# A change to a kernel

A Trainium2 kernel in Tile. Each change is traced through the code before it is run; then its result is given, and at the end why.

## The inputs

From the reference program:

~~~python
kernel_name = 'mk_seq_postln_d1_jaxref_r8_d91f28'
~~~

The reference program's inputs, by name, type and shape:

~~~text
L0_attn_x: float32 [8, 512, 256]
L0_attn_w_qkv: float32 [256, 768]
L0_attn_w_out: float32 [256, 256]
L0_ffn_gate_w: float32 [16, 256]
L0_ffn_gate_b: float32 [16]
L0_ffn_w1: float32 [16, 176, 256]
L0_ffn_b1: float32 [16, 176]
L0_ffn_w2: float32 [16, 256, 176]
L0_ffn_b2: float32 [16, 256]
L0_ffn_w3: float32 [16, 176, 256]
L0_ffn_b3: float32 [16, 176]
L0_ffn_ws1: float32 [352, 256]
L0_ffn_bs1: float32 [352]
L0_ffn_ws2: float32 [256, 352]
L0_ffn_bs2: float32 [256]
L0_ffn_ws3: float32 [352, 256]
L0_ffn_bs3: float32 [352]
~~~

## The kernel

This version passes the check below.

~~~python
from contextlib import ExitStack
import concourse.bass as bass
import concourse.tile as tile
from concourse import mybir
from concourse.bass import ds, ts
from concourse.masks import make_causal_mask, make_identity
from concourse._compat import with_exitstack
F32 = mybir.dt.float32
I32 = mybir.dt.int32
AF = mybir.ActivationFunctionType
ALU = mybir.AluOpType
AX = mybir.AxisListType
ET = mybir.EngineType
PSUM = bass.MemoryType.PSUM
DRAM = bass.MemoryType.DRAM
P = 128
NEG = -1.0e30
BIG = 3.4e38
EPS = 1e-05
HD = 16
TOP_K = 6
NOWHERE = 1 << 20
GROUPS = (2, 4, 2)
SWAP = [(i + HD) % 32 for i in range(32)]
@with_exitstack
def attn_moe_postln_kernel(
    ctx: ExitStack,
    tc: tile.TileContext,
    x: bass.AP,
    w_qkv: bass.AP,
    w_out: bass.AP,
    gate_w: bass.AP,
    gate_b: bass.AP,
    w1: bass.AP,
    w3: bass.AP,
    w2: bass.AP,
    b1: bass.AP,
    b3: bass.AP,
    b2: bass.AP,
    out: bass.AP,
):
    nc = tc.nc
    B, S, D = x.shape
    NT = S // P
    ND = D // P
    E = gate_w.shape[1]
    EH = w1.shape[1] // (E + 2)
    HC = EH // 2
    HR = E * EH
    HS = 2 * EH
    WE = 2 * 2 * EH + 2 * D
    NH = (HR + HS + P - 1) // P
    NHS = NH - HR // P
    assert D == 2 * P and S == 512 and HR % P == 0 and sum(GROUPS) == B
    def rows(j):
        return min(P, HS - j * P)
    const = ctx.enter_context(tc.tile_pool(name="const", bufs=1))
    one = ctx.enter_context(tc.tile_pool(name="one", bufs=1))
    two = ctx.enter_context(tc.tile_pool(name="two", bufs=2))
    three = ctx.enter_context(tc.tile_pool(name="three", bufs=3))
    four = ctx.enter_context(tc.tile_pool(name="four", bufs=4))
    eight = ctx.enter_context(tc.tile_pool(name="eight", bufs=8))
    ten = ctx.enter_context(tc.tile_pool(name="ten", bufs=8))
    dram = ctx.enter_context(tc.tile_pool(name="dram", bufs=1, space=DRAM))
    ps_s = ctx.enter_context(tc.tile_pool(name="ps_s", bufs=4, space=PSUM))
    ps_o = ctx.enter_context(tc.tile_pool(name="ps_o", bufs=1, space=PSUM))
    ps = ctx.enter_context(tc.tile_pool(name="ps", bufs=3, space=PSUM))
    xts = {}
    def load_x(b):
        t = two.tile([P, NT, E + D], F32, tag="x", name=f"x_{b}")
        nc.sync.dma_start(out=t[:, :, E:], in_=x[b].rearrange("(t p) d -> p t d", p=P))
        xts[b] = t
    load_x(0)
    wqkv_sb = const.tile([P, ND, 3 * D], F32, name="wqkv_sb")
    nc.scalar.dma_start(out=wqkv_sb, in_=w_qkv.rearrange("(c p) n -> p c n", p=P))
    wout_sb = const.tile([P, ND, D], F32, name="wout_sb")
    nc.sync.dma_start(out=wout_sb, in_=w_out.rearrange("(c p) n -> p c n", p=P))
    gw_sb = const.tile([P, ND, E], F32, name="gw_sb")
    nc.sync.dma_start(out=gw_sb, in_=gate_w.rearrange("(c p) n -> p c n", p=P))
    gb_sb = const.tile([P, E], F32, name="gb_sb")
    nc.sync.dma_start(out=gb_sb, in_=gate_b.partition_broadcast(P))
    b1_sb = const.tile([P, NH], F32, name="b1_sb")
    nc.sync.dma_start(out=b1_sb, in_=b1)
    b3_sb = const.tile([P, NH], F32, name="b3_sb")
    nc.sync.dma_start(out=b3_sb, in_=b3)
    ws13_sb = const.tile([P, ND, 2 * HS], F32, name="ws13_sb")
    for i, w in enumerate((w1, w3)):
        nc.sync.dma_start(
            out=ws13_sb[:, :, ts(i, HS)], in_=w[:, HR:].rearrange("(c p) n -> p c n", p=P)
        )
    ws2_sb = const.tile([P, NHS, D], F32, name="ws2_sb")
    for j in range(NHS):
        r0 = HR + j * P
        nc.sync.dma_start(out=ws2_sb[: rows(j), j, :], in_=w2[r0 : r0 + rows(j), :])
    LAST = rows(NHS - 1)
    assert LAST < P and HC < P
    nc.sync.dma_start(out=ws2_sb[LAST : LAST + 1, NHS - 1, :], in_=b2[E : E + 1, :])
    load_x(1)
    we_sb = const.tile([P, E * WE], F32, name="we_sb")
    wev = we_sb.rearrange("p (e n) -> p e n", e=E)
    for c in range(ND):
        for i, w in enumerate((w1, w3)):
            nc.sync.dma_start(
                out=wev[:, :, (2 * c + i) * EH : (2 * c + i + 1) * EH],
                in_=w[ts(c, P), :HR].rearrange("p (e n) -> p e n", e=E),
            )
    for c in range(2):
        nc.sync.dma_start(
            out=wev[:HC, :, 4 * EH + c * D : 4 * EH + (c + 1) * D],
            in_=w2[:HR, :].rearrange("(e c p) d -> c p e d", c=2, p=HC)[c],
        )
    nc.sync.dma_start(
        out=wev[HC : HC + 1, :, 4 * EH + D :], in_=b2[:E, :].unsqueeze(0)
    )
    ident = const.tile([P, P], F32, name="ident")
    make_identity(nc, ident)
    none = const.tile([P, E + S], F32, name="none")
    mask = none[:, E:]
    nc.gpsimd.memset(mask[:, : S - P], 0.0)
    nc.vector.memset(none[:, :E].bitcast(I32), NOWHERE)
    make_causal_mask(nc, mask[:, S - P :], NEG)
    par = const.tile([P, 2], F32, name="par")
    nc.vector.tensor_reduce(
        par, ident.rearrange("p (g s i) -> p s g i", s=2, i=HD), AX.XY, ALU.add
    )
    lower = const.tile([P, E, E], F32, name="lower")
    nc.gpsimd.memset(lower, 1.0)
    nc.gpsimd.affine_select(
        out=lower,
        in_=lower,
        pattern=[[1, E], [-1, E]],
        compare_op=ALU.is_gt,
        fill=0.0,
        base=0,
        channel_multiplier=0,
    )
    ones = const.tile([P, P], F32, name="ones")
    nc.gpsimd.memset(ones, 1.0)
    before = const.tile([P, P], F32, name="before")
    nc.gpsimd.affine_select(
        out=before,
        in_=ones,
        pattern=[[1, P]],
        compare_op=ALU.is_gt,
        fill=0.0,
        base=0,
        channel_multiplier=-1,
    )
    kio = const.tile([P, TOP_K], F32, name="kio")
    nc.gpsimd.iota(
        kio, [[1, TOP_K]], base=0, channel_multiplier=0, allow_small_or_imprecise_dtypes=True
    )
    eio = const.tile([P, E], F32, name="eio")
    nc.gpsimd.iota(
        eio, [[1, E]], base=0, channel_multiplier=0, allow_small_or_imprecise_dtypes=True
    )
    pio = const.tile([P, 1], F32, name="pio")
    nc.gpsimd.iota(
        pio, [[0, 1]], base=0, channel_multiplier=1, allow_small_or_imprecise_dtypes=True
    )
    pio6 = const.tile([P, 1], F32, name="pio6")
    nc.gpsimd.iota(
        pio6, [[0, 1]], base=0, channel_multiplier=TOP_K, allow_small_or_imprecise_dtypes=True
    )
    tio = const.tile([P, NT * max(GROUPS)], F32, name="tio")
    nc.gpsimd.iota(
        tio,
        [[P, NT * max(GROUPS)]],
        base=0,
        channel_multiplier=0,
        allow_small_or_imprecise_dtypes=True,
    )
    nhalf = const.tile([P, 1], F32, name="nhalf")
    nc.gpsimd.memset(nhalf, -0.5)
    hbs1 = const.tile([P, NHS], F32, name="hbs1")
    nc.vector.tensor_scalar_mul(hbs1, b1_sb[:, HR // P :], 0.5)
    bs3_sb = b3_sb[:, HR // P :]
    v2 = const.tile([P, NT, 8, 3, HD], F32, name="v2")
    nc.gpsimd.memset(v2, 1.0)
    hTs = []
    for i in range(2):
        t = const.tile([P, 2, P], F32, tag=f"hT{i}", name=f"hT{i}")
        nc.gpsimd.memset(t, 1.0)
        hTs.append(t)
    sh_last = const.tile([P, S], F32, name="sh_last")
    nc.gpsimd.memset(sh_last, 1.0)
    flats = dram.tile([2, HR], F32, tag="flats", name="flats")
    shift = dram.tile([E, 2 * EH], F32, tag="shift", name="shift")
    def shifts():
        for i, b_sb in enumerate((b1_sb, b3_sb)):
            pt = ps.tile([HR // P, P], F32, tag="ps", name=f"bt_{i}")
            nc.tensor.transpose(pt, b_sb[:, : HR // P], ident)
            bt = two.tile([HR // P, P], F32, tag="xgT", name=f"bts_{i}")
            nc.vector.tensor_copy(bt, pt)
            nc.sync.dma_start(out=flats[i].rearrange("(j p) -> j p", p=P), in_=bt)
        lack = ten.tile([E, 2, EH], F32, tag="eT", name="lack")
        nc.sync.dma_start(out=lack, in_=flats.rearrange("i (e n) -> e i n", e=E))
        for c in range(ND):
            have = four.tile([E, 2, EH], F32, tag="yg", name=f"have_{c}")
            for i, w in enumerate((w1, w3)):
                nc.sync.dma_start(
                    out=have[:, i, :],
                    in_=w[(c + 1) * P - 1, :HR].rearrange("(e n) -> e n", e=E),
                )
            nc.vector.tensor_sub(lack, lack, have)
        nc.vector.tensor_scalar_mul(lack, lack, 0.5)
        nc.sync.dma_start(out=shift, in_=lack.rearrange("e i n -> e (i n)"))
    def shift_weights(e):
        c = four.tile([P, 2 * EH], F32, tag="yg", name=f"shift_{e}")
        nc.sync.dma_start(out=c, in_=shift[e].partition_broadcast(P))
        w = wev[:, e, : 4 * EH].rearrange("p (c n) -> p c n", c=ND)
        nc.vector.tensor_add(w, w, c.unsqueeze(1).to_broadcast([P, ND, 2 * EH]))
    def moments(xt, nm):
        st = four.tile([P, nc.vector.BN_STATS_DIM], F32, tag="st", name=f"st_{nm}")
        nc.vector.bn_stats(st, xt)
        mv = four.tile([P, nc.vector.BN_AGGR_DIM], F32, tag="mv", name=f"mv_{nm}")
        nc.vector.bn_aggr(mv, st)
        rstd = four.tile([P, 1], F32, tag="rstd", name=f"rstd_{nm}")
        nc.vector.tensor_scalar_add(mv[:, 1:2], mv[:, 1:2], EPS)
        nc.gpsimd.tensor_tensor(rstd, mv[:, 1:2], nhalf, ALU.pow)
        return mv, rstd
    def scale(xt, mv, rstd):
        nc.vector.tensor_scalar(xt, xt, mv[:, 0:1], rstd, ALU.subtract, ALU.mult)
    class Group:
        pass
    groups, group_of = [], {}
    for g, n in enumerate(GROUPS):
        o = Group()
        o.g = g
        o.batches = list(range(sum(GROUPS[:g]), sum(GROUPS[: g + 1])))
        o.cap = n * S + P
        o.tiles = n * S * TOP_K // P + E - 1
        assert o.tiles <= P
        o.xs = dram.tile([(E * o.cap) + E * P, E + D], F32, tag=f"xs{g}", name=f"xs_{g}")
        o.ys = dram.tile([n * S * TOP_K, D], F32, tag=f"ys{g}", name=f"ys_{g}")
        o.acc = dram.tile([n * S, D], F32, tag=f"acc{g}", name=f"acc_{g}")
        o.count = None
        o.scatters = []
        groups.append(o)
        for b in o.batches:
            group_of[b] = o
    x1Ts, kept = {}, {}
    clock = {"now": 0}
    due = {}
    def later(n, fn):
        due.setdefault(clock["now"] + n, ([], []))[n > 1].append(fn)
    vals = []
    for i in range(2):
        t = const.tile([P, 3, E], F32, tag=f"vals{i}", name=f"vals{i}")
        nc.gpsimd.tensor_copy(t[:, 1, :], eio)
        vals.append(t)
    def attention(b):
        grp = group_of[b]
        st = {}
        def transpose_x():
            xT = st["xT"] = one.tile([P, ND, S], F32, tag="xT", name=f"xT_{b}")
            for c in range(ND):
                tp = ps.tile([P, S], F32, tag="ps", name=f"xp_{b}_{c}")
                for t in range(NT):
                    nc.tensor.transpose(tp[:, ts(t, P)], xts[b][:, t, E + c * P : E + (c + 1) * P], ident)
                nc.scalar.copy(xT[:, c, :], tp)
        def project_qk(m):
            xT = st["xT"]
            if m == 0:
                st["qT"] = one.tile([P, ND, 2, S], F32, tag="qT", name=f"qT_{b}")
                st["kT"] = one.tile([P, ND, S], F32, tag="kT", name=f"kT_{b}")
            qT, kT = st["qT"], st["kT"]
            for w in range(2):
                pr = ps.tile([P, S], F32, tag="ps", name=f"qk_{b}_{m}_{w}")
                for c in range(ND):
                    nc.tensor.matmul(
                        pr,
                        lhsT=wqkv_sb[:, c, w * D + m * P : w * D + (m + 1) * P],
                        rhs=xT[:, c, :],
                        start=(c == 0),
                        stop=(c == ND - 1),
                    )
                if w == 0:
                    for i in range(2):
                        nc.vector.tensor_scalar_mul(qT[:, m, i, :], pr, par[:, i : i + 1])
                else:
                    nc.scalar.copy(kT[:, m, :], pr)
        def project_v():
            xT = st["xT"]
            for t in range(NT):
                pv = ps.tile([P, D], F32, tag="ps", name=f"v_{b}_{t}")
                for c in range(ND):
                    nc.tensor.matmul(
                        pv,
                        lhsT=xT[:, c, ts(t, P)],
                        rhs=wqkv_sb[:, c, 2 * D : 3 * D],
                        start=(c == 0),
                        stop=(c == ND - 1),
                    )
                (nc.scalar.copy if t % 2 else nc.vector.tensor_copy)(
                    v2[:, t, :, ::2, :], pv.rearrange("p (g s i) -> p g s i", s=2, i=HD)
                )
        def scores(q, m, s):
            n = (q + 1) * P
            qT, kT = st["qT"], st["kT"]
            es = []
            nb = four.tile([P, 4], F32, tag="nb", name=f"nb_{b}_{q}_{m}_{s}")
            scs = []
            for r in range(4):
                sc = ps_s.tile([P, S], F32, tag="sc", name=f"sc_{b}_{q}_{m}_{s}_{r}")
                nc.tensor.matmul(
                    sc[:, :n],
                    lhsT=qT[ts(r, 32), m, s, ts(q, P)],
                    rhs=kT[ts(r, 32), m, :n],
                    start=True,
                    stop=True,
                )
                scs.append(sc)
            for r in range(4):
                e = eight.tile([P, S], F32, tag="e", name=f"e_{b}_{q}_{m}_{s}_{r}")
                nc.vector.tensor_tensor_reduce(
                    out=e[:, :n],
                    in0=scs[r][:, :n],
                    in1=mask[:, S - n :],
                    scale=-0.25,
                    scalar=BIG,
                    op0=ALU.add,
                    op1=ALU.min,
                    accum_out=nb[:, r : r + 1],
                )
                nc.gpsimd.tensor_scalar(
                    e[:, :n], e[:, :n], -1.0, nb[:, r : r + 1], ALU.mult, ALU.add
                )
                es.append(e)
            return es
        def turn_weights(q, m, s, es):
            eTs = []
            for k in range(q + 1):
                tp = ps.tile([P, S], F32, tag="ps", name=f"tp_{b}_{q}_{m}_{s}_{k}")
                for r in range(4):
                    nc.tensor.transpose(tp[:, ts(r, P)], es[r][:, ts(k, P)], ident)
                eT = ten.tile([P, S], F32, tag="eT", name=f"eT_{b}_{q}_{m}_{s}_{k}")
                nc.scalar.activation(eT, tp, AF.Exp)
                eTs.append(eT)
            return eTs
        def weighted_v(q, m, s, eTs, po):
            for k in range(q + 1):
                for r in range(4):
                    nc.tensor.matmul(
                        po[ts(r, 32), m, s, :],
                        lhsT=v2[:, k, 4 * m + r, s : s + 2, :].rearrange("p h i -> p (h i)"),
                        rhs=eTs[k][:, ts(r, P)],
                        start=(k == 0),
                        stop=(k == q),
                    )
        def normalize(q, m, po, aT):
            nm = f"{b}_{q}_{m}"
            po = po[:, m]
            t = []
            for i in range(2):
                a = two.tile([P, P], F32, tag=f"t{i}", name=f"t{i}_{nm}")
                nc.scalar.mul(a, po[:, i, :], par[:, 1:2])
                t.append(a)
            later(1, lambda: divide(nm, m, po, t, aT))
        def divide(nm, m, po, t, aT):
            den = two.tile([P, P], F32, tag="den", name=f"den_{nm}")
            nc.vector.scalar_tensor_tensor(
                t[0], po[:, 1, :], par[:, 0:1], t[0], ALU.mult, ALU.add
            )
            nc.vector.stream_shuffle(den, t[0], SWAP)
            nc.vector.reciprocal(den, den)
            nc.vector.scalar_tensor_tensor(
                t[1], po[:, 0, :], par[:, 0:1], t[1], ALU.mult, ALU.add
            )
            nc.vector.tensor_mul(aT[:, m, :], t[1], den)
        def finish_tokens(t, aT):
            pr = ps.tile([P, D], F32, tag="ps", name=f"pr_{b}_{t}")
            for c in range(ND):
                nc.tensor.matmul(
                    pr,
                    lhsT=aT[:, c, :],
                    rhs=wout_sb[:, c, :],
                    start=(c == 0),
                    stop=(c == ND - 1),
                )
            xt = xts[b]
            nc.vector.tensor_add(xt[:, t, E:], pr, xt[:, t, E:])
            mv, rstd = moments(xt[:, t, E:], f"a_{b}_{t}")
            later(1, lambda: scale(xt[:, t, E:], mv, rstd))
        def transpose_tokens(t):
            tp = ps.tile([P, ND, P], F32, tag="ps", name=f"x1p_{b}_{t}")
            for c in range(ND):
                nc.tensor.transpose(tp[:, c, :], xts[b][:, t, E + c * P : E + (c + 1) * P], ident)
            if t == 0:
                x1Ts[b] = one.tile([P, ND, S], F32, tag="x1T", name=f"x1T_{b}")
            nc.scalar.copy(x1Ts[b][:, :, ts(t, P)], tp)
        def gate(t):
            pl = ps.tile([P, E], F32, tag="ps", name=f"pl_{b}_{t}")
            for c in range(ND):
                nc.tensor.matmul(
                    pl,
                    lhsT=x1Ts[b][:, c, ts(t, P)],
                    rhs=gw_sb[:, c, :],
                    start=(c == 0),
                    stop=(c == ND - 1),
                )
            nm = f"{b}_{t}"
            shp = [P, E]
            nmx = two.tile([P, 1], F32, tag="nmx", name=f"nmx_{nm}")
            nc.vector.tensor_reduce(nmx, pl, AX.X, ALU.max, negate=True)
            ex = two.tile(shp, F32, tag="ex", name=f"ex_{nm}")
            sm = two.tile([P, 1], F32, tag="sm", name=f"sm_{nm}")
            nc.scalar.activation(ex, pl, AF.Exp, bias=nmx[:, 0:1], accum_out=sm[:, 0:1])
            later(1, lambda: compare(t, ex, sm))
        def compare(t, ex, sm):
            nm = f"{b}_{t}"
            shp = [P, E]
            nc.vector.reciprocal(sm, sm)
            v = vals[t % 2]
            pb = v[:, 2, :]
            nc.vector.tensor_scalar_mul(pb, ex, sm[:, 0:1])
            bi = two.tile(shp, F32, tag="bi", name=f"bi_{nm}")
            nc.vector.tensor_add(bi, pb, gb_sb)
            shp2 = [P, E, E]
            bj = bi.unsqueeze(1).to_broadcast(shp2)
            bii = bi.unsqueeze(2).to_broadcast(shp2)
            gt = one.tile(shp2, F32, tag="ohc", name=f"gt_{nm}")
            eq = one.tile(shp2, F32, tag="all3", name=f"eq_{nm}")
            nc.vector.tensor_tensor(gt, bj, bii, ALU.is_gt)
            nc.vector.tensor_tensor(eq, bj, bii, ALU.is_equal)
            nc.gpsimd.tensor_mul(eq, eq, lower)
            nc.gpsimd.tensor_add(gt, gt, eq)
            later(1, lambda: choose(t, gt))
        def choose(t, gt):
            nm = f"{b}_{t}"
            shp = [P, E]
            rank = two.tile(shp, F32, tag="rank", name=f"rank_{nm}")
            nc.vector.tensor_reduce(rank, gt, AX.X, ALU.add)
            sel = two.tile(shp, F32, tag="sel", name=f"sel_{nm}")
            nc.vector.tensor_scalar(sel, rank, TOP_K - 0.5, None, ALU.is_lt)
            st["gate", t] = rank, sel
        def place(t):
            nm = f"{b}_{t}"
            rank, sel = st.pop(("gate", t))
            v = vals[t % 2]
            cnt = ps.tile([P, 2, E], F32, tag="ps", name=f"cnt_{nm}")
            for i, w in enumerate((before, ones)):
                nc.tensor.matmul(cnt[:, i, :], lhsT=w, rhs=sel, start=True, stop=True)
            run = four.tile([P, E], F32, tag="run", name=f"run_{nm}")
            if grp.count is None:
                nc.vector.tensor_copy(v[:, 0, :], cnt[:, 0, :])
                nc.vector.tensor_copy(run, cnt[:, 1, :])
            else:
                nc.vector.tensor_add(v[:, 0, :], cnt[:, 0, :], grp.count)
                nc.vector.tensor_add(run, cnt[:, 1, :], grp.count)
            grp.count = run
            first = ((b - grp.batches[0]) * S + t * P) * TOP_K
            nc.vector.tensor_scalar(
                xts[b][:, t, :E].bitcast(I32), rank, pio6[:, 0:1], float(first), ALU.add, ALU.add
            )
            oh = two.tile([P, TOP_K, E], F32, tag="oh", name=f"oh_{nm}")
            nc.vector.tensor_tensor(
                oh,
                rank.unsqueeze(1).to_broadcast([P, TOP_K, E]),
                kio.unsqueeze(2).to_broadcast([P, TOP_K, E]),
                ALU.is_equal,
            )
            shp3 = [P, TOP_K, 3, E]
            all3 = one.tile(shp3, F32, tag="all3", name=f"all3_{nm}")
            nc.gpsimd.tensor_mul(
                all3, oh.unsqueeze(2).to_broadcast(shp3), v.unsqueeze(1).to_broadcast(shp3)
            )
            later(1, lambda: keep(t, all3))
        def keep(t, all3):
            nm = f"{b}_{t}"
            kp = two.tile([P, 3, TOP_K], F32, tag="kp", name=f"kp_{nm}")
            nc.vector.tensor_reduce(kp.rearrange("p i k -> p k i"), all3, AX.X, ALU.add)
            if t == 0:
                kept[b] = eight.tile([P, NT, TOP_K], F32, tag="kept", name=f"kept_{b}")
            nc.vector.tensor_copy(kept[b][:, t], kp[:, 2])
            idi = two.tile([P, TOP_K], I32, tag="idi", name=f"idi_{nm}")
            nc.vector.scalar_tensor_tensor(
                idi, kp[:, 1], float(grp.cap), kp[:, 0], ALU.mult, ALU.add
            )
            st["idi", t] = idi
        def send(t, k0):
            idi = st["idi", t]
            for k in (k0, k0 + 1):
                d = nc.gpsimd.indirect_dma_start(
                    out=grp.xs,
                    out_offset=bass.IndirectOffsetOnAxis(ap=idi[:, k : k + 1], axis=0),
                    in_=xts[b][:, t, :],
                    in_offset=None,
                )
                key = f"scatter_{grp.g}"
                tc.declare_no_dep(
                    d.ins, group=key, reason="scatters of a group write disjoint slots"
                )
                tc.add_to_no_dep_group(key, d.ins)
        steps = [(q, m, s) for q in range(NT) for m in range(ND) for s in range(2)]
        done = {}
        def front(i):
            if i < len(steps):
                done[i] = scores(*steps[i])
        def back(i):
            add_up(i)
            if 1 <= i <= len(steps):
                done[i - 1] = turn_weights(*steps[i - 1], done[i - 1])
        def add_up(i):
            if not 0 <= i - 2 < len(steps):
                return
            q, m, s = steps[i - 2]
            if (m, s) == (0, 0):
                done["po"] = ps_o.tile([P, ND, 2, P], F32, tag="po", name=f"po_{b}_{q}")
                done["aT"] = one.tile([P, ND, P], F32, tag="aT", name=f"aT_{b}_{q}")
            weighted_v(q, m, s, done.pop(i - 2), done["po"])
            if s == 1:
                normalize(q, m, done["po"], done["aT"])
            if (m, s) == (ND - 1, 1):
                aT = done["aT"]
                later(2, lambda: finish_tokens(q, aT))
                later(4, lambda: transpose_tokens(q))
                later(5, lambda: gate(q))
                later(8, lambda: place(q))
                for i in range(3):
                    later(9 + i, lambda i=i: send(q, 2 * i))
        first = [transpose_x, lambda: project_qk(0), lambda: project_qk(1), project_v]
        units = [
            (lambda i=i: front(i), lambda i=i: back(i)) for i in range(len(steps) + 2)
        ]
        return first, units
    def shared_units(b):
        grp = group_of[b]
        hs = {}
        def hidden(j):
            n, x1T = rows(j), x1Ts[b]
            pa = ps.tile([P, S], F32, tag="ps", name=f"pa_{b}_{j}")
            pb = ps.tile([P, S], F32, tag="ps", name=f"pb_{b}_{j}")
            for i, acc in enumerate((pa, pb)):
                for c in range(ND):
                    nc.tensor.matmul(
                        acc[:n, :],
                        lhsT=ws13_sb[:, c, i * HS + j * P : i * HS + j * P + n],
                        rhs=x1T[:, c, :],
                        start=(c == 0),
                        stop=(c == ND - 1),
                    )
            ha = ten.tile([P, S], F32, tag="eT", name=f"sha_{b}_{j}")
            nc.scalar.activation(
                ha[:n, :], pa[:n, :], AF.Identity, bias=hbs1[:n, j : j + 1], scale=0.5
            )
            h = sh_last
            if j < NHS - 1:
                h = two.tile([P, S], F32, tag="sh", name=f"sh_{b}_{j}")
            nc.scalar.activation(h[:n, :], ha[:n, :], AF.Tanh)
            hb = ten.tile([P, S], F32, tag="eT", name=f"shb_{b}_{j}")
            nc.vector.scalar_tensor_tensor(
                hb[:n, :], pb[:n, :], bs3_sb[:n, j : j + 1], ha[:n, :], ALU.add, ALU.mult
            )
            hs[j] = h
            later(
                1,
                lambda: nc.vector.scalar_tensor_tensor(
                    h[:n, :], h[:n, :], 1.0, hb[:n, :], ALU.add, ALU.mult
                ),
            )
        def collect(t):
            py = ps.tile([P, D], F32, tag="ps", name=f"spy_{b}_{t}")
            for j in range(NHS):
                n = rows(j) + (j == NHS - 1)
                nc.tensor.matmul(
                    py,
                    lhsT=hs[j][:n, ts(t, P)],
                    rhs=ws2_sb[:n, j, :],
                    start=(j == 0),
                    stop=(j == NHS - 1),
                )
            z = xts[b][:, t, E:]
            nc.vector.tensor_add(z, py, z)
            at = (b - grp.batches[0]) * S + t * P
            nc.sync.dma_start(out=grp.acc[at : at + P, :], in_=z)
        units = [lambda j=j: hidden(j) for j in range(NHS)]
        units += [lambda t=t: collect(t) for t in range(NT)]
        return units
    why = "clamped on the chip, and a count of what it counts"
    def table(grp):
        g = grp.g
        nx = NT * len(grp.batches)
        shp = [P, E, nx]
        cmp = one.tile(shp, F32, tag="ohc", name=f"cmp_{g}")
        nc.vector.tensor_tensor(
            cmp,
            grp.count.unsqueeze(2).to_broadcast(shp),
            tio[:, :nx].unsqueeze(1).to_broadcast(shp),
            ALU.is_gt,
        )
        n = two.tile([P, E], F32, tag="ntile", name=f"ntile_{g}")
        nc.vector.tensor_reduce(n, cmp, AX.X, ALU.add)
        lo = one.tile([P, E, E], F32, tag="all3", name=f"lo_{g}")
        nc.vector.tensor_mul(lo, lower, n.unsqueeze(1).to_broadcast([P, E, E]))
        first = four.tile([P, E], F32, tag="first", name=f"first_{g}")
        grp.first = first
        nc.vector.tensor_reduce(first, lo, AX.X, ALU.add)
        past = two.tile([P, E], F32, tag="past", name=f"past_{g}")
        nc.vector.tensor_add(past, first, n)
        nc.vector.tensor_scalar(past, past, pio[:, 0:1], None, ALU.is_le)
        er = two.tile([P, 2], F32, tag="er", name=f"er_{g}")
        nc.vector.tensor_reduce(er[:, 0:1], past, AX.X, ALU.add)
        nc.vector.tensor_mul(past, past, n)
        i0 = two.tile([P, 1], F32, tag="i0", name=f"i0_{g}")
        nc.vector.tensor_reduce(i0, past, AX.X, ALU.add)
        nc.vector.tensor_sub(i0, pio, i0)
        nc.vector.tensor_scalar(i0, i0, float(P), None, ALU.mult)
        nc.vector.scalar_tensor_tensor(
            er[:, 1:2], er[:, 0:1], float(grp.cap), i0, ALU.mult, ALU.add
        )
        nc.vector.tensor_scalar(
            er[:, 1:2], er[:, 1:2], float(E * grp.cap + (E - 1) * P), None, ALU.min
        )
        nc.vector.tensor_scalar(er[:, 0:1], er[:, 0:1], float(E - 1), None, ALU.min)
        grp.er = er
        ends = two.tile([1, E], I32, tag="ends", name=f"ends_{g}")
        nc.vector.scalar_tensor_tensor(
            ends, eio[0:1, :], float(grp.cap), grp.count[0:1, :], ALU.mult, ALU.add
        )
        key = f"scatter_{g}"
        fills = []
        for i in range(0, E, 4):
            _, at = nc.values_load_multi_w_load_instructions(
                ends[0:1, i : i + 4],
                engines=[ET.SP],
                min_val=0,
                max_val=E * grp.cap,
                skip_runtime_bounds_check_because=why,
            )
            for r in at:
                fills.append(nc.sync.dma_start(out=grp.xs[ds(r, P), :], in_=none[:, : E + D]))
        fills.append(
            nc.sync.dma_start(
                out=grp.xs[E * grp.cap :, :].rearrange("(p n) d -> p n d", n=E),
                in_=none[:, : E + D].unsqueeze(1).to_broadcast([P, E, E + D]),
            )
        )
        for d in fills:
            tc.declare_no_dep(d.ins, group=key, reason="these slots are no token's")
            tc.add_to_no_dep_group(key, d.ins)
    def spread(grp):
        g = grp.g
        rows_ps = []
        for i in range(2):
            pt = ps.tile([1, P], F32, tag="ps", name=f"pt_{g}_{i}")
            nc.tensor.transpose(pt, grp.er[:, i : i + 1], ident)
            ti = two.tile([1, P], I32, tag=f"ti{i}", name=f"ti_{g}_{i}")
            nc.vector.tensor_copy(ti, pt)
            rows_ps.append(ti)
        grp.te, grp.tr = rows_ps
    def expert_units(grp):
        g = grp.g
        st = {"bank": 0}
        def bank(name, shape):
            st["bank"] += 1
            if g == len(groups) - 1 and st["bank"] % 2:
                return ps_s.tile(shape, F32, tag="sc", name=name)
            return ps.tile(shape, F32, tag="ps", name=name)
        def fetch(j):
            if j >= grp.tiles:
                return
            if j % 4 == 0:
                n = min(4, grp.tiles - j)
                _, st["e"] = nc.values_load_multi_w_load_instructions(
                    grp.te[0:1, j : j + n],
                    engines=[ET.PE, ET.SP],
                    min_val=0,
                    max_val=E - 1,
                    skip_runtime_bounds_check_because=why,
                )
                _, st["r"] = nc.values_load_multi_w_load_instructions(
                    grp.tr[0:1, j : j + n],
                    engines=[ET.SP],
                    min_val=0,
                    max_val=E * grp.cap + (E - 1) * P,
                    skip_runtime_bounds_check_because=why,
                )
            e, r = st["e"][j % 4], st["r"][j % 4]
            xg = three.tile([P, D], F32, tag="xg", name=f"xg_{g}_{j}")
            nc.sync.dma_start(out=xg, in_=grp.xs[ds(r, P), E:])
            at = eight.tile([P, 1], F32, tag="yat", name=f"yat_{g}_{j}")
            nc.sync.dma_start(out=at, in_=grp.xs[ds(r, P), ds(e, 1)])
            st["xg", j] = xg, e
            st["at", j] = at
        def turn(j):
            tp = bank(f"tb_{g}_{j}", [P, 4, P])
            if j + 1 < grp.tiles:
                xg = st["xg", j + 1][0]
                for c in range(ND):
                    nc.tensor.transpose(tp[:, c, :], xg[:, ts(c, P)], ident)
            if 0 <= j - 2:
                h, e = st["h", j - 2]
                for c in range(2):
                    nc.tensor.transpose(tp[:HC, 2 + c, :], h[:, ts(c, HC)], ident)
            if j + 1 < grp.tiles:
                xgT = two.tile([P, ND, P], F32, tag="xgT", name=f"xgT_{g}_{j}")
                nc.scalar.activation(
                    xgT, tp[:, :ND, :], AF.Identity, bias=ident[:, P - 1 :]
                )
                st["xgT", j + 1] = xgT
            if 0 <= j - 2:
                hT = hTs[j % 2]
                nc.scalar.copy(hT[:HC], tp[:HC, 2:, :])
                st["hT", j - 2] = hT
        def up(j):
            e = st["xg", j][1]
            xgT = st["xgT", j]
            pab = bank(f"pab_{g}_{j}", [P, 2 * EH])
            for c in range(ND):
                nc.tensor.matmul(
                    pab,
                    lhsT=xgT[:, c, :],
                    rhs=we_sb[:, ds(e * WE + c * 2 * EH, 2 * EH)],
                    start=(c == 0),
                    stop=(c == ND - 1),
                )
            h = three.tile([P, EH], F32, tag="h", name=f"h_{g}_{j}")
            nc.scalar.activation(h, pab[:, :EH], AF.Tanh, scale=0.5)
            nc.vector.scalar_tensor_tensor(h, h, 1.0, pab[:, :EH], ALU.add, ALU.mult)
            nc.vector.scalar_tensor_tensor(h, h, 0.5, pab[:, EH:], ALU.mult, ALU.mult)
            st["h", j] = h, e
        def down(j):
            if j < 0:
                return
            hT, e = st["hT", j], st["h", j][1]
            py = bank(f"py_{g}_{j}", [P, D])
            for c in range(2):
                nc.tensor.matmul(
                    py,
                    lhsT=hT[: HC + c, c, :],
                    rhs=we_sb[: HC + c, ds(e * WE + 4 * EH + c * D, D)],
                    start=(c == 0),
                    stop=(c == 1),
                )
            y = three.tile([P, D], F32, tag="y", name=f"y_{g}_{j}")
            nc.scalar.copy(y, py)
            d = nc.gpsimd.indirect_dma_start(
                out=grp.ys,
                out_offset=bass.IndirectOffsetOnAxis(ap=st["at", j].bitcast(I32), axis=0),
                in_=y,
                in_offset=None,
                bounds_check=len(grp.batches) * S * TOP_K - 1,
                oob_is_err=False,
            )
            key = f"rows_{g}"
            tc.declare_no_dep(d.ins, group=key, reason="a token's six rows are different rows")
            tc.add_to_no_dep_group(key, d.ins)
        def start():
            for j in range(3):
                fetch(j)
            turn(-1)
        units = [start]
        for j in range(grp.tiles + 2):
            def unit(j=j):
                fetch(j + 3)
                turn(j)
                if j < grp.tiles:
                    up(j)
                down(j - 2)
            units.append(unit)
        return units
    def combine_units(grp):
        tiles = [(b, t) for b in grp.batches for t in range(NT)]
        st = {}
        def load(i):
            if i >= len(tiles):
                return
            b, t = tiles[i]
            at = (b - grp.batches[0]) * S + t * P
            o = three.tile([P, D], F32, tag="o", name=f"o_{b}_{t}")
            nc.sync.dma_start(out=o, in_=grp.acc[at : at + P, :])
            yk = []
            for k in range(0, TOP_K, 2):
                pool, tag = (eight, "e") if grp.g else (four, "yg")
                y2 = pool.tile([P, 2, D], F32, tag=tag, name=f"yg_{b}_{t}_{k}")
                nc.sync.dma_start(
                    out=y2,
                    in_=grp.ys[at * TOP_K : (at + P) * TOP_K, :].rearrange(
                        "(p k) d -> p k d", k=TOP_K
                    )[:, k : k + 2, :],
                )
                yk += [y2[:, 0, :], y2[:, 1, :]]
            st[i] = o, yk
        def total(i):
            b, t = tiles[i]
            o, yk = st.pop(i)
            for k, y in enumerate(yk):
                nc.vector.scalar_tensor_tensor(
                    o, y, kept[b][:, t, k : k + 1], o, ALU.mult, ALU.add
                )
            st["last", i] = o, *moments(o, f"f_{b}_{t}")
        def leave(i):
            if i < 0:
                return
            b, t = tiles[i]
            o, mv, rstd = st.pop(("last", i))
            scale(o, mv, rstd)
            nc.sync.dma_start(out=out[b, ts(t, P), :], in_=o)
        units = [lambda: load(0)]
        for i in range(len(tiles)):
            units.append(lambda i=i: (load(i + 1), total(i), leave(i - 1)))
        units.append(lambda: leave(len(tiles) - 1))
        return units
    parts = [attention(b) for b in range(B)]
    line, sent = [], {}
    def nothing():
        pass
    def add(fn, behind=nothing):
        line.append((fn, behind))
    for fn in parts[0][0]:
        add(fn)
    rest = []
    for b in range(B):
        own = parts[b][1]
        for i, (fn, behind) in enumerate(own[:-2]):
            if i >= 5 and rest:
                add(lambda fn=fn, also=rest.pop(0): (fn(), also()), behind)
            else:
                add(fn, behind)
        nxt = parts[b + 1][0] if b + 1 < B else [nothing] * 4
        add(lambda a=own[-2][0], c=nxt[0]: (a(), c()), own[-2][1])
        add(lambda a=own[-1][0], c=nxt[1]: (a(), c()), own[-1][1])
        sent[b] = len(line) - 1 + 11
        add(nxt[2])
        add(nxt[3])
        rest = shared_units(b)
        if b + 2 < B:
            rest.append(lambda b=b: load_x(b + 2))
    for _ in range(10):
        add(nothing)
    for fn in rest:
        add(fn)
    LEAD = 7
    starts = [sent[g.batches[-1]] for g in groups]
    beside = {}
    def put(at, fn):
        beside.setdefault(min(at, len(line)), []).append(fn)
    put(10, shifts)
    for e in range(E):
        put(14 + e, lambda e=e: shift_weights(e))
    for g, grp in enumerate(groups):
        put(starts[g], lambda grp=grp: table(grp))
        put(starts[g] + 2, lambda grp=grp: spread(grp))
        units = expert_units(grp)
        put(starts[g] + 4, units[0])
        units = units[1:]
        if g >= 1:
            c = combine_units(groups[g - 1])
            k = max(1, len(units) // len(c))
            for i, u in enumerate(c):
                units.insert(min(len(units), 8 + i * (k + 1)), u)
        lo = starts[g] + LEAD
        hi = starts[g + 1] + LEAD if g + 1 < len(groups) else lo
        for i, u in enumerate(units):
            put(lo + (hi - lo) * i // len(units), u)
    with tc.manual_schedule(engines={ET.PE, ET.DVE, ET.Activation}):
        for i, (fn, behind) in enumerate(line):
            clock["now"] = i
            ends, then = due.pop(i, ([], []))
            for f in ends:
                f()
            fn()
            for f in then:
                f()
            for f in beside.pop(i, []):
                f()
            behind()
        for i in sorted(beside):
            for f in beside[i]:
                f()
        for fn in combine_units(groups[-1]):
            fn()
_INS = ["x", "w_qkv", "w_out", "gate_w", "gate_b", "w1", "w3", "w2", "b1", "b3", "b2"]
def kernel(**inputs):
    import numpy as np
    import concourse.bacc as bacc
    from concourse.bass_utils import run_bass_kernel_spmd
    f = {k[3:]: np.asarray(v) for k, v in inputs.items()}
    d = f["attn_x"].shape[-1]
    def units(routed, shared):
        return np.concatenate([routed.reshape(-1, d), shared]).T
    def columns(routed, shared):
        a = np.concatenate([routed.reshape(-1), shared])
        return np.pad(a, (0, -a.size % P)).reshape(-1, P).T
    given = {
        "x": f["attn_x"],
        "w_qkv": f["attn_w_qkv"],
        "w_out": f["attn_w_out"],
        "gate_w": f["ffn_gate_w"].T,
        "gate_b": f["ffn_gate_b"],
        "w1": units(f["ffn_w1"], f["ffn_ws1"]),
        "w3": units(f["ffn_w3"], f["ffn_ws3"]),
        "w2": np.concatenate(
            [f["ffn_w2"].transpose(0, 2, 1).reshape(-1, d), f["ffn_ws2"].T]
        ),
        "b1": columns(f["ffn_b1"], f["ffn_bs1"]),
        "b3": columns(f["ffn_b3"], f["ffn_bs3"]),
        "b2": np.concatenate([f["ffn_b2"], f["ffn_bs2"][None]]),
    }
    nc = bacc.Bacc("TRN2", target_bir_lowering=False, num_devices=1)
    arrays, args = {}, []
    for name in _INS:
        a = np.ascontiguousarray(given[name])
        arrays[f"in_{name}"] = a
        args.append(
            nc.dram_tensor(
                f"in_{name}", a.shape, mybir.dt.from_np(a.dtype), kind="ExternalInput"
            ).ap()
        )
    o = nc.dram_tensor("out_0", f["attn_x"].shape, F32, kind="ExternalOutput").ap()
    with tile.TileContext(nc) as tc:
        attn_moe_postln_kernel(tc, *args, o)
    r = run_bass_kernel_spmd(nc, [arrays], core_ids=[0])
    return r.results[0]["out_0"]
~~~

## The check

Each version is built for the chip and then run in the instruction-level simulator with its race detector on. The run must end, and the outputs must be finite and agree with the reference within bounds. A version can fail by a data race, a semaphore race, a deadlock, NaN or inf, wrong values, a read of memory that it has not written, or a refusal by the build. The simulator fills memory that was never written with NaN and refuses most reads of bytes that still belong to an earlier tile. Tile gives a tile its slot at its first write; tiles of one tag take their slots in the order in which the code first writes them, while other ready work may be reordered; a deadlock over slots is found when the kernel is built.

## Change 1, to the kernel above

~~~diff
--- before.py
+++ after.py
@@ -61,6 +61,7 @@
     four = ctx.enter_context(tc.tile_pool(name="four", bufs=4))
     eight = ctx.enter_context(tc.tile_pool(name="eight", bufs=8))
     ten = ctx.enter_context(tc.tile_pool(name="ten", bufs=8))
+    many = ctx.enter_context(tc.tile_pool(name="many", bufs=14))
     dram = ctx.enter_context(tc.tile_pool(name="dram", bufs=1, space=DRAM))
     ps_s = ctx.enter_context(tc.tile_pool(name="ps_s", bufs=4, space=PSUM))
     ps_o = ctx.enter_context(tc.tile_pool(name="ps_o", bufs=1, space=PSUM))
@@ -193,8 +194,11 @@
             bt = two.tile([HR // P, P], F32, tag="xgT", name=f"bts_{i}")
             nc.vector.tensor_copy(bt, pt)
             nc.sync.dma_start(out=flats[i].rearrange("(j p) -> j p", p=P), in_=bt)
+        later(6, load_shifts)
+    def load_shifts():
         lack = ten.tile([E, 2, EH], F32, tag="eT", name="lack")
         nc.sync.dma_start(out=lack, in_=flats.rearrange("i (e n) -> e i n", e=E))
+        haves = []
         for c in range(ND):
             have = four.tile([E, 2, EH], F32, tag="yg", name=f"have_{c}")
             for i, w in enumerate((w1, w3)):
@@ -202,14 +206,19 @@
                     out=have[:, i, :],
                     in_=w[(c + 1) * P - 1, :HR].rearrange("(e n) -> e n", e=E),
                 )
-            nc.vector.tensor_sub(lack, lack, have)
-        nc.vector.tensor_scalar_mul(lack, lack, 0.5)
-        nc.sync.dma_start(out=shift, in_=lack.rearrange("e i n -> e (i n)"))
+            haves.append(have)
+        def end_shifts():
+            for have in haves:
+                nc.vector.tensor_sub(lack, lack, have)
+            nc.vector.tensor_scalar_mul(lack, lack, 0.5)
+            nc.sync.dma_start(out=shift, in_=lack.rearrange("e i n -> e (i n)"))
+        later(6, end_shifts)
     def shift_weights(e):
         c = four.tile([P, 2 * EH], F32, tag="yg", name=f"shift_{e}")
         nc.sync.dma_start(out=c, in_=shift[e].partition_broadcast(P))
         w = wev[:, e, : 4 * EH].rearrange("p (c n) -> p c n", c=ND)
-        nc.vector.tensor_add(w, w, c.unsqueeze(1).to_broadcast([P, ND, 2 * EH]))
+        c = c.unsqueeze(1).to_broadcast([P, ND, 2 * EH])
+        later(2, lambda: nc.vector.tensor_add(w, w, c))
     def moments(xt, nm):
         st = four.tile([P, nc.vector.BN_STATS_DIM], F32, tag="st", name=f"st_{nm}")
         nc.vector.bn_stats(st, xt)
@@ -217,7 +226,8 @@
         nc.vector.bn_aggr(mv, st)
         rstd = four.tile([P, 1], F32, tag="rstd", name=f"rstd_{nm}")
         nc.vector.tensor_scalar_add(mv[:, 1:2], mv[:, 1:2], EPS)
-        nc.gpsimd.tensor_tensor(rstd, mv[:, 1:2], nhalf, ALU.pow)
+        with tc.high_priority(offset=300):
+            nc.gpsimd.tensor_tensor(rstd, mv[:, 1:2], nhalf, ALU.pow)
         return mv, rstd
     def scale(xt, mv, rstd):
         nc.vector.tensor_scalar(xt, xt, mv[:, 0:1], rstd, ALU.subtract, ALU.mult)
@@ -243,7 +253,7 @@
     clock = {"now": 0}
     due = {}
     def later(n, fn):
-        due.setdefault(clock["now"] + n, ([], []))[n > 1].append(fn)
+        due.setdefault(clock["now"] + n, ([], []))[n > 2].append(fn)
     vals = []
     for i in range(2):
         t = const.tile([P, 3, E], F32, tag=f"vals{i}", name=f"vals{i}")
@@ -277,7 +287,7 @@
                     )
                 if w == 0:
                     for i in range(2):
-                        nc.vector.tensor_scalar_mul(qT[:, m, i, :], pr, par[:, i : i + 1])
+                        nc.scalar.mul(qT[:, m, i, :], pr, par[:, i : i + 1])
                 else:
                     nc.scalar.copy(kT[:, m, :], pr)
         def project_v():
@@ -423,9 +433,10 @@
             eq = one.tile(shp2, F32, tag="all3", name=f"eq_{nm}")
             nc.vector.tensor_tensor(gt, bj, bii, ALU.is_gt)
             nc.vector.tensor_tensor(eq, bj, bii, ALU.is_equal)
-            nc.gpsimd.tensor_mul(eq, eq, lower)
-            nc.gpsimd.tensor_add(gt, gt, eq)
-            later(1, lambda: choose(t, gt))
+            with tc.high_priority(offset=300):
+                nc.gpsimd.tensor_mul(eq, eq, lower)
+                nc.gpsimd.tensor_add(gt, gt, eq)
+            later(2, lambda: choose(t, gt))
         def choose(t, gt):
             nm = f"{b}_{t}"
             shp = [P, E]
@@ -462,10 +473,11 @@
             )
             shp3 = [P, TOP_K, 3, E]
             all3 = one.tile(shp3, F32, tag="all3", name=f"all3_{nm}")
-            nc.gpsimd.tensor_mul(
-                all3, oh.unsqueeze(2).to_broadcast(shp3), v.unsqueeze(1).to_broadcast(shp3)
-            )
-            later(1, lambda: keep(t, all3))
+            with tc.high_priority(offset=300):
+                nc.gpsimd.tensor_mul(
+                    all3, oh.unsqueeze(2).to_broadcast(shp3), v.unsqueeze(1).to_broadcast(shp3)
+                )
+            later(2, lambda: keep(t, all3))
         def keep(t, all3):
             nm = f"{b}_{t}"
             kp = two.tile([P, 3, TOP_K], F32, tag="kp", name=f"kp_{nm}")
@@ -513,12 +525,12 @@
                 normalize(q, m, done["po"], done["aT"])
             if (m, s) == (ND - 1, 1):
                 aT = done["aT"]
-                later(2, lambda: finish_tokens(q, aT))
-                later(4, lambda: transpose_tokens(q))
-                later(5, lambda: gate(q))
-                later(8, lambda: place(q))
+                later(3, lambda: finish_tokens(q, aT))
+                later(5, lambda: transpose_tokens(q))
+                later(6, lambda: gate(q))
+                later(10, lambda: place(q))
                 for i in range(3):
-                    later(9 + i, lambda i=i: send(q, 2 * i))
+                    later(13 + i, lambda i=i: send(q, 2 * i))
         first = [transpose_x, lambda: project_qk(0), lambda: project_qk(1), project_v]
         units = [
             (lambda i=i: front(i), lambda i=i: back(i)) for i in range(len(steps) + 2)
@@ -677,9 +689,10 @@
                     skip_runtime_bounds_check_because=why,
                 )
             e, r = st["e"][j % 4], st["r"][j % 4]
-            xg = three.tile([P, D], F32, tag="xg", name=f"xg_{g}_{j}")
+            pool, tag = (eight, "e") if g == len(groups) - 1 else (three, "xg")
+            xg = pool.tile([P, D], F32, tag=tag, name=f"xg_{g}_{j}")
             nc.sync.dma_start(out=xg, in_=grp.xs[ds(r, P), E:])
-            at = eight.tile([P, 1], F32, tag="yat", name=f"yat_{g}_{j}")
+            at = many.tile([P, 1], F32, tag="yat", name=f"yat_{g}_{j}")
             nc.sync.dma_start(out=at, in_=grp.xs[ds(r, P), ds(e, 1)])
             st["xg", j] = xg, e
             st["at", j] = at
@@ -746,14 +759,15 @@
             key = f"rows_{g}"
             tc.declare_no_dep(d.ins, group=key, reason="a token's six rows are different rows")
             tc.add_to_no_dep_group(key, d.ins)
+        ahead = 6 if g == len(groups) - 1 else 3
         def start():
-            for j in range(3):
+            for j in range(ahead):
                 fetch(j)
             turn(-1)
         units = [start]
         for j in range(grp.tiles + 2):
             def unit(j=j):
-                fetch(j + 3)
+                fetch(j + ahead)
                 turn(j)
                 if j < grp.tiles:
                     up(j)
@@ -768,11 +782,14 @@
                 return
             b, t = tiles[i]
             at = (b - grp.batches[0]) * S + t * P
-            o = three.tile([P, D], F32, tag="o", name=f"o_{b}_{t}")
+            pool, tag = (four, "yg") if grp.g else (three, "o")
+            o = pool.tile([P, D], F32, tag=tag, name=f"o_{b}_{t}")
             nc.sync.dma_start(out=o, in_=grp.acc[at : at + P, :])
             yk = []
             for k in range(0, TOP_K, 2):
-                pool, tag = (eight, "e") if grp.g else (four, "yg")
+                pool, tag = (ten, "eT") if grp.g else (four, "yg")
+                if grp is groups[-1] and i % 2:
+                    pool, tag = eight, "e"
                 y2 = pool.tile([P, 2, D], F32, tag=tag, name=f"yg_{b}_{t}_{k}")
                 nc.sync.dma_start(
                     out=y2,
@@ -797,9 +814,10 @@
             o, mv, rstd = st.pop(("last", i))
             scale(o, mv, rstd)
             nc.sync.dma_start(out=out[b, ts(t, P), :], in_=o)
-        units = [lambda: load(0)]
+        ahead = 2 if grp is groups[-1] else 1
+        units = [lambda: [load(i) for i in range(ahead)]]
         for i in range(len(tiles)):
-            units.append(lambda i=i: (load(i + 1), total(i), leave(i - 1)))
+            units.append(lambda i=i: (load(i + ahead), total(i), leave(i - 1)))
         units.append(lambda: leave(len(tiles) - 1))
         return units
     parts = [attention(b) for b in range(B)]
@@ -814,20 +832,20 @@
     for b in range(B):
         own = parts[b][1]
         for i, (fn, behind) in enumerate(own[:-2]):
-            if i >= 5 and rest:
+            if i >= 7 and rest:
                 add(lambda fn=fn, also=rest.pop(0): (fn(), also()), behind)
             else:
                 add(fn, behind)
         nxt = parts[b + 1][0] if b + 1 < B else [nothing] * 4
         add(lambda a=own[-2][0], c=nxt[0]: (a(), c()), own[-2][1])
         add(lambda a=own[-1][0], c=nxt[1]: (a(), c()), own[-1][1])
-        sent[b] = len(line) - 1 + 11
+        sent[b] = len(line) - 1 + 15
         add(nxt[2])
         add(nxt[3])
         rest = shared_units(b)
         if b + 2 < B:
             rest.append(lambda b=b: load_x(b + 2))
-    for _ in range(10):
+    for _ in range(14):
         add(nothing)
     for fn in rest:
         add(fn)
@@ -836,9 +854,9 @@
     beside = {}
     def put(at, fn):
         beside.setdefault(min(at, len(line)), []).append(fn)
-    put(10, shifts)
+    put(6, shifts)
     for e in range(E):
-        put(14 + e, lambda e=e: shift_weights(e))
+        put(22 + e, lambda e=e: shift_weights(e))
     for g, grp in enumerate(groups):
         put(starts[g], lambda grp=grp: table(grp))
         put(starts[g] + 2, lambda grp=grp: spread(grp))
~~~

### Trace

1. Hunks, in order.
- A pool `many` (14 buffers) is added for `yat`, whose tiles are `[P, 1]`.
- `shifts` is split in three by `later(6, ...)`. `lack` is in `eT`, the `have` tiles are in `yg`.
- `shift_weights` delays its add by 2 units.
- Three GpSimd places are wrapped in `tc.high_priority`.
- `later` puts n = 2 in the list that runs before the unit.
- The `qT` scaling moves from VectorE to ScalarE.
- `choose` and `keep` go from 1 to 2 units behind their callers. Tags `ohc` and `all3` (pool `one`, one slot each) are concerned.
- finish/transpose/gate/place/send go from 2/4/5/8/9+ to 3/5/6/10/13+.
- Last group: `xg` goes to tag `e` and `ahead` is 6. Combine changes tags among `yg`, `eT` and `e`, with `ahead` 2 at the end.
- The main line: `i >= 7`, `sent` +15, 14 empty units, `put(6, shifts)`, `put(22 + e, ...)`.

2. Pool `many`. `at` of j is fetched at unit j - ahead and read by `down(j)` in unit j + 2. With `ahead = 6`, tiles j to j + 8 are live, 9 of 14. This fits.

3. Shifts. `shifts` runs at line 6, `load_shifts` at 12, `end_shifts` at 18, and `shift_weights(0)` at 22. `later` and `clock` are defined before any of these is called. `lack` holds one `eT` slot over lines 12 to 18. `add_up(i)` runs before `turn_weights`, so at most 4 weight tiles are live next to it: 5 of 8. The `yg` tiles of `shift_weights` live 2 units, so about 3 of 4. The flats/shift DRAM order is left to Tile's tracking. Nothing fails here.

4. `nc.scalar.mul(qT[:, m, i, :], pr, par[:, i : i + 1])` reads PSUM and writes SBUF with a `[P, 1]` scale. The Trainium skill's ScalarE page lets scale be a per-partition pointer and lets ScalarE read PSUM. The operand is legal.

5. The gate chain, with real line numbers. Batch 0 has four `first` units, so unit i of `own` is line 4 + i. `add_up(i)` schedules the chain when `steps[i - 2]` has (m, s) = (1, 1): i = 5, 9, 13, 17, a period of 4 lines. For t = 0 it is called in `behind` at line 9:
- `gate(0)` at 15.
- `compare(0)` at 16 by `later(1, ...)`.
- `choose(0)` at 18 by `later(2, lambda: choose(t, gt))`.
- `place(0)` at 19.
- `keep(0)` at 21 by `later(2, lambda: keep(t, all3))`.

For t = 1, called at line 13: `gate(1)` at 19, `compare(1)` at 20, `choose(1)` at 22, `place(1)` at 23, `keep(1)` at 25.

6. Does a one-slot tile get crossed? `eq = one.tile(shp2, F32, tag="all3", ...)` and `all3 = one.tile(shp3, F32, tag="all3", ...)` share one slot. The order of code is:
- line 19: GpSimd's `tensor_mul(all3, ...)` first writes `all3_0_0`;
- line 20: `nc.vector.tensor_tensor(eq, bj, bii, ALU.is_equal)` first writes `eq_0_1`;
- line 21: `nc.vector.tensor_reduce(kp..., all3, AX.X, ALU.add)` reads `all3_0_0`.

`eq_0_1` needs the slot, which is released only after the read in `keep(0)`. Both are VectorE instructions, and the `is_equal` stands before the reduce. The whole line runs inside `tc.manual_schedule(engines={ET.PE, ET.DVE, ET.Activation})`, so VectorE is among the engines given a manual order. The `is_equal` waits for the reduce, which sits behind it.

7. Could the order of lists within a line rescue it? `compare(1)` is in due[20] and `keep(0)` is in due[21]. They are different lines, so no list order changes this. `high_priority` covers only the GpSimd instructions, not `keep`'s reduce. Before the change, compare, place and keep stood at u+6, u+8 and u+9, with the next compare at u+10, so the lifetime ended first. Now keep is at u+12 and the next compare at u+11. The cycle closes within batch 0.

8. Is `ohc` crossed within a batch? `gt` is written at u+7 and read by `choose` at u+9; the next is at u+11. It is not crossed there. `table` also uses `ohc`: `sent` puts it 15 lines after own unit 17. The next batch starts 20 lines later, so this is its unit 12. Its `compare(0)` is at unit 5 + 7 = 12, in `ends`, and `choose(0)` at 14. `table` runs in `beside` at 12, so `cmp` is first written on VectorE between `gt`'s write and `choose`'s read. That is a second cycle of the same kind, after groups 0 and 1.

9. Remaining places. `x1T` has one slot. `HC < P` gives EH at most 254, hence NHS at most 4, so `hidden` occupies units 7 to 10 at most. The next batch's `transpose_tokens(0)` is in `then` at unit 10, after that unit's `fn`. This closes. `send(3)` ends at unit 12 of the next batch, and `collect(3)` runs at unit 10 + NHS. It would precede the last send only for NHS of 2 or less.

10. Last group and combine. `xg` in tag `e` has about 7 live of 8. Final combine: `o` has i - 1 to i + 2 live, 4 of 4, and `leave(i - 1)` comes before the next load. `y2` alternates `eT` and `e`, with 6 of 8 each. These fit. For the last batch, the 14 empty units carry the sends to the end.

11. Weighing. The `all3` cycle is met first and holds on every schedule that keeps VectorE's written order; the `ohc` cycle at `table` would follow. The possible `send`/`collect` order would be wrong values, but only after a build. The only doubt is whether the manual schedule lets VectorE pull `keep` forward, which the printed lines do not show. The forecast is a deadlock over the slot of tag `all3`, found at build.

Verdict before the run: it deadlocks (chance of passing: 5 in 100).

### Result

The version deadlocked.

~~~text
DeadlockException: Deadlock detected!
Tile x_2_2289 (needed by I-2290, InstDMACopy from kernel.py::72) is waiting for a slot of tag 'x' of pool 'two' (bufs=2); all of that tag's slots are held by x_0_90, x_1_112.
Tile shift_4_1435 (needed by I-1436, InstDMACopy from kernel.py::218) is waiting for a slot of tag 'yg' of pool 'four' (bufs=4); all of that tag's slots are held by shift_0_1266, shift_1_1309, shift_2_1360, shift_3_1390.
Tile eq_0_1_1120 (needed by I-1122, InstTensorTensor from kernel.py::435) is waiting for a slot of tag 'all3' of pool 'one' (bufs=1); all of that tag's slots are held by all3_0_0_1057.
If the tiles on a line above must be live at the same time, raise bufs= for their tag or give some of them another tag.
  line 930, in kernel: with tile.TileContext(nc) as tc:
~~~

## Trying a fix

Step 6 found it: `eq_0_1_1120` waits for the one `all3` slot, held by `all3_0_0_1057`, because `later(10, lambda: place(q))` puts `keep` after the next `compare`. The repair must order `keep` first. Steps 8 and 9 name the same slip at `table`'s `ohc` and at `send`.

~~~diff
--- before.py
+++ after.py
@@ -529,7 +529,7 @@
                 later(5, lambda: transpose_tokens(q))
                 later(6, lambda: gate(q))
-                later(10, lambda: place(q))
+                later(9, lambda: place(q))
                 for i in range(3):
-                    later(13 + i, lambda i=i: send(q, 2 * i))
+                    later(11 + i, lambda i=i: send(q, 2 * i))
         first = [transpose_x, lambda: project_qk(0), lambda: project_qk(1), project_v]
         units = [
@@ -840,5 +840,5 @@
         add(lambda a=own[-2][0], c=nxt[0]: (a(), c()), own[-2][1])
         add(lambda a=own[-1][0], c=nxt[1]: (a(), c()), own[-1][1])
-        sent[b] = len(line) - 1 + 15
+        sent[b] = len(line) - 1 + 14
         add(nxt[2])
         add(nxt[3])
~~~

`keep` now falls on the next `compare`'s line and enters its list one line earlier, so the reduce comes first. `table` runs at unit 11, before `compare(0)` at 12. Sends end at unit 10, before `collect(3)` at 11 or later for any `NHS`. No space is added. The main risk is a hidden fault in the last group, where `ahead = 6` keeps more register values live; the counted slots there fit. Chance of passing: 77 in 100.

The patched version passed the check.

The run confirms that the deadlock is gone; the patched version was not run on a chip. The patch cures it by reordering the program. It gives up part of the delays: `place` now falls on `choose`'s line, and `send` starts on `keep`'s. "Steps 8 and 9 name the same slip" is false of step 9: its late `send` would carry wrong values, not block a slot. "The repair must order `keep` first" is too strict for the `all3` wait: the message also offers more `bufs` or another tag, which would let both tiles be live. No run tested the `send` and `sent` hunks alone.

## Why change 1 failed

The rule, from the message and the code: a one-slot tag cannot get its next writer ahead of the previous tile's last reader on one ordered engine. In the passing kernel `keep` came nine units after the start of a tile's chain and the next `compare` ten, so the reader always stood first. The `yg` line is likely a consequence: the delayed `tensor_add` calls stand behind the blocked instruction. So is the `x` line, since `x_0` still has readers to come.

On a chip. The build stops while the instructions are being ordered, so no program exists and nothing reaches a chip.

The trace in hindsight. Steps 5 to 7 decided it: "`eq_0_1` needs the slot, which is released only after the read in `keep(0)`", the pair the message prints.

Step 3 miscounts "about 3 of 4": the add for `shift_0` is issued before the load of `shift_2`, so 2 are live in written order.

Step 10 miscounts "about 7 live of 8": unit j fetches tile j + 6 and turns tile j + 1, so 6 are live.

Step 11's doubt is settled: VectorE did not pull `keep` forward. Step 8's `ohc` cycle recounts correctly, but no run showed it; the patched version puts `table` one line earlier, ahead of that `compare`. Step 9 left `NHS` open, but the printed shapes and code give 3: `collect(3)` runs at unit 13, after the last send at unit 12, so that fault was not real.

To carry over. When a software pipeline's stages are delayed, recount for each tag, with one slot or several, whether a first write that needs an occupied slot now precedes, on an engine under `tc.manual_schedule`, the last use of the tile that must free it.
